# A change to a kernel

A Trainium2 kernel in raw Bass. Each change is traced through the code before it is run; then its result is given, and at the end why.

## The inputs

The reference program's inputs, by name, type and shape:

~~~text
x: float32 [3125, 256]
src: int32 [50000]
dst: int32 [50000]
edge_type_8: int32 [50000]
edge_weight: float32 [50000]
L0_gnn_weight: float32 [256, 256]
L0_gnn_bias: float32 [256]
L1_gnn_weight: float32 [8, 256, 256]
L1_gnn_bias: float32 [256]
~~~

## The kernel

This version passes the check below.

~~~python
import concourse.bass as bass
from concourse import mybir
from contextlib import ExitStack
def gnn_kernel(nc, x, src, dst, etype, ew, w0, b0, w1, b1, out):
    f32, i32 = mybir.dt.float32, mybir.dt.int32
    bf16, f16 = mybir.dt.bfloat16, mybir.dt.float16
    ALU = mybir.AluOpType
    ACT = mybir.ActivationFunctionType
    AX = mybir.AxisListType
    ds = bass.ds
    P = 128
    N, D = x.shape
    E = src.shape[0]
    R = w1.shape[0]
    KC = D // P
    NB = -(-N // P)
    NFULL = N // P
    NREST = N - NFULL * P
    NP = NB * P
    EP = 125
    EC = E // EP
    T = -(-E // P) + NB
    U = 16
    AHEAD = 8
    TI = T // U
    CI = EC // U
    assert EP * EC == E and TI * U == T and CI * U == EC and CI == NB and TI == CI + 1
    TU = 5
    assert NB % TU == 0 and D == KC * P and P == 128
    SR = 4
    G = 8
    RF = 4
    NSF = (5, 2)
    EPS = 1e-5
    KEY_LOW = 16
    table0 = nc.dram_tensor("table0", [NP, D], f32, kind="Internal").ap()
    table1 = nc.dram_tensor("table1", [R * NP, D], f32, kind="Internal").ap()
    tables = (table0, table1)
    ctx = ExitStack()
    with ctx:
        def sb(name, shape, dt=f32):
            return ctx.enter_context(nc.sbuf_tensor(name, shape, dt))
        def sem(name):
            return ctx.enter_context(nc.semaphore(name))
        iota_p = sb("iota_p", [P, P])
        iota_g16 = sb("iota_g16", [P, P, G], f16)
        iota_t16 = sb("iota_t16", [P, T], f16)
        part = sb("part", [P, 1])
        ident = sb("ident", [P, P])
        before = sb("before", [P, P])
        upto = sb("upto", [NB, NB])
        ones = sb("ones", [P, P])
        zeros16 = sb("zeros16", [P, T], bf16)
        bias0 = sb("bias0", [P, D])
        bias1 = sb("bias1", [P, D])
        w0_sb = sb("w0_sb", [P, KC, D])
        x_sb = sb("x_sb", [P, NB, D])
        x1_sb = sb("x1_sb", [P, NB, D])
        agg1 = x_sb
        st_sum = sb("st_sum", [P, NB])
        st_sq = sb("st_sq", [P, NB])
        st_mean = sb("st_mean", [P, NB])
        st_std = sb("st_std", [P, NB])
        rstd = sb("rstd", [P, NB])
        shift = sb("shift", [P, NB])
        bn6 = sb("bn6", [P, NB, 6])
        eps_t = sb("eps_t", [P, 1])
        h_ring = sb("h_ring", [P, TU, D])
        hT_ring = sb("hT_ring", [P, TU, KC, P])
        src_i = sb("src_i", [EP, EC], i32)
        dst_i = sb("dst_i", [EP, EC], i32)
        type_i = sb("type_i", [EP, EC], i32)
        ew_f = sb("ew_f", [EP, EC])
        ew16 = [sb(f"ew16_{i}", [EP, EC], bf16) for i in range(3)]
        tmp_i = sb("tmp_i", [EP, EC], i32)
        tmp_f = sb("tmp_f", [EP, EC])
        row_f = sb("row_f", [EP, EC])
        bucket = sb("bucket", [EP, EC], f16)
        key_hi = sb("key_hi", [EP, EC])
        key_lo = sb("key_lo", [EP, EC])
        hi16 = [sb(f"hi16_{i}", [EP, EC], f16) for i in range(2)]
        lo16 = [sb(f"lo16_{i}", [EP, EC], f16) for i in range(2)]
        pos_t = [sb(f"pos_t{i}", [EP, EC]) for i in range(2)]
        pos_p = [sb(f"pos_p{i}", [EP, EC], f16) for i in range(2)]
        mask_mem = sb("mask_mem", [P, NB * EC], bf16)
        mask = mask_mem[0:EP, :].rearrange("p (b c) -> p b c", b=NB)
        w1_sb = mask_mem[:, 0:2 * KC * R * D].bitcast(f32).rearrange("p (k r d) -> p k r d", k=KC, r=R)
        scan = sb("scan", [P, P * 80])
        scan3 = scan[0:EP, 0:NB * EC].rearrange("p (b c) -> p b c", b=NB)
        stage1 = scan[:, 0:TU * R * D].rearrange("p (u r d) -> p u r d", u=TU, r=R)
        row_tot = sb("row_tot", [EP, NB])
        tot_i = sb("tot_i", [P, NB], i32)
        tiles_f = sb("tiles_f", [P, NB])
        tile_end = sb("tile_end", [P, NB])
        offs = sb("offs", [P, NB])
        col_i = sb("col_i", [NB, 1], i32)
        col_f = sb("col_f", [NB, 1])
        col_end = sb("col_end", [NB, 1])
        ended = h_ring[0:NB, 1:TU, :].rearrange("p u d -> p (u d)")[:, 0:T]
        tile_off = [sb(f"tile_off{i}", [1, T], i32) for i in range(2)]
        oh_t = sb("oh_t", [EP, SR, T], bf16)
        oh_p = sb("oh_p", [EP, 2, P, G], f16)
        idx = [sb(f"idx{i}", [P, T], i32) for i in range(2)]
        local = [sb(f"local{i}", [P, T]) for i in range(2)]
        ew_s = sb("ew_s", [P, T])
        idx_ring = sb("idx_ring", [P, U], i32)
        rows = sb("rows", [P, U, D])
        oh_f = [sb(f"oh_f{k}", [EP, 2, P, G], f16)[:, :, :, :] for k in range(2)] + [
            rows[0:EP, 4 * k:4 * k + 4, :].bitcast(bf16).rearrange("p (r u) d -> p r (u d)", r=2)
            .rearrange("p r (m g) -> p r m g", g=G) for k in range(3)]
        oh_m = sb("oh_m", [P, U, P])
        free0 = oh_m[:, :, :].rearrange("p u m -> p (u m)")
        scratch = (free0, scan)
        bank = [ctx.enter_context(nc.psum_tensor(f"bank{i}", [P, 512], f32)) for i in range(8)]
        def transposed(u):
            return bank[(0, 1, 2, 5, 6)[u]][:, 0:D].rearrange("p (k n) -> p k n", k=KC)
        def table_bank(g):
            return bank[3 + g % 2]
        RANK = bank[7]
        MSG0, MSGN = 2, 4
        G1 = R // 2
        assert G1 == 4
        s_const = sem("s_const")
        s_ident = sem("s_ident")
        s_edges = sem("s_edges")
        s_x = sem("s_x")
        s_w = sem("s_w")
        s_bias = sem("s_bias")
        s_dve = sem("s_dve")
        s_act = sem("s_act")
        s_mask = sem("s_mask")
        s_scan = sem("s_scan")
        s_rowtot = [sem(f"s_rowtot{i}") for i in range(2)]
        s_total = [sem(f"s_total{i}") for i in range(2)]
        s_colend = [sem(f"s_colend{i}") for i in range(2)]
        s_colcum = [sem(f"s_colcum{i}") for i in range(2)]
        s_ended = [sem(f"s_ended{i}") for i in range(2)]
        s_tilerow = [sem(f"s_tilerow{i}") for i in range(2)]
        s_ohp = sem("s_ohp")
        s_sortready = sem("s_sortready")
        s_sortfree = sem("s_sortfree")
        s_sorted = [sem(f"s_sorted{i}") for i in range(2)]
        s_decoded = [sem(f"s_decoded{i}") for i in range(2)]
        s_stats = [sem(f"s_stats{i}") for i in range(2)]
        s_std = [sem(f"s_std{i}") for i in range(2)]
        s_norm = [sem(f"s_norm{i}") for i in range(2)]
        s_h = [sem(f"s_h{i}") for i in range(2)]
        s_tp = [sem(f"s_tp{i}") for i in range(2)]
        s_hT = [sem(f"s_hT{i}") for i in range(2)]
        s_mm = [sem(f"s_mm{i}") for i in range(2)]
        s_staged = [sem(f"s_staged{i}") for i in range(2)]
        s_stored0 = sem("s_stored0")
        s_stored1 = [sem(f"s_stored1_{u}") for u in range(TU)]
        s_bankfree = [sem(f"s_bankfree{i}") for i in range(2)]
        s_agg = [sem(f"s_agg{i}") for i in range(2)]
        s_idx = sem("s_idx")
        s_gather = [sem(f"s_gather{u}") for u in range(U)]
        s_ohm = sem("s_ohm")
        s_ohw = sem("s_ohw")
        s_msg = sem("s_msg")
        s_acc = sem("s_acc")
        s_final = sem("s_final")
        s_out = sem("s_out")
        s_place = sem("s_place")
        block = ctx.enter_context(nc.Block())
        @block.sync
        def _(sp):
            def edges(a):
                return a.rearrange("(p c) -> p c", p=EP)
            sp.dma_start(dst_i[:, :], edges(dst)).then_inc(s_edges, 16)
            sp.dma_start(src_i[:, :], edges(src)).then_inc(s_edges, 16)
            sp.dma_start(type_i[:, :], edges(etype)).then_inc(s_edges, 16)
            sp.dma_start(ew_f[:, :], edges(ew)).then_inc(s_edges, 16)
            sp.wait_ge(s_const, 2)
            sp.dma_start(x_sb[0:NREST, NFULL, :], x[NFULL * P:N, :]).then_inc(s_x, 16)
            sp.dma_start(x_sb[:, 0:NFULL, :],
                         x[0:NFULL * P, :].rearrange("(b p) d -> p b d", p=P)).then_inc(s_x, 16)
            sp.dma_start(w0_sb[:, :, :], w0.rearrange("(k p) d -> p k d", p=P)).then_inc(s_w, 16)
            sp.dma_start(bias0[:, :], b0.partition_broadcast(P)).then_inc(s_bias, 16)
            sp.dma_start(bias1[:, :], b1.partition_broadcast(P)).then_inc(s_bias, 16)
            with sp.Fori(0, NB) as b:
                sp.wait_ge(s_staged[0], b + 1)
                sp.dma_start(table0[ds(b * P, P), :], x1_sb[:, ds(b, 1), :]).then_inc(s_stored0, 16)
            sp.wait_ge(s_place, 1)
            for k in range(KC):
                sp.dma_start(w1_sb[:, k, :, :],
                             w1[:, k * P:(k + 1) * P, :].rearrange("r p d -> p r d")).then_inc(s_w, 16)
            table1_rows = table1.rearrange("(r n) d -> n r d", r=R)
            with sp.Fori(0, NB // TU) as i:
                for u in range(TU):
                    sp.wait_ge(s_bankfree[1], i * (TU * G1) + (u + 1) * G1)
                    sp.dma_start(table1_rows[ds(i * (TU * P) + u * P, P), :, :],
                                 stage1[:, u, :, :]).then_inc(s_stored1[u], 16)
            sp.wait_ge(s_final, 1)
            sp.dma_start(out[0:NFULL * P, :].rearrange("(b p) d -> p b d", p=P),
                         x1_sb[:, 0:NFULL, :]).then_inc(s_out, 16)
            sp.dma_start(out[NFULL * P:N, :], x1_sb[0:NREST, NFULL, :]).then_inc(s_out, 16)
            sp.wait_ge(s_out, 32)
        @block.gpsimd
        def _(pool):
            allow = dict(allow_small_or_imprecise_dtypes=True)
            nc.gpsimd.iota(iota_p[:, :], pattern=[[1, P]], base=0, channel_multiplier=0, **allow)
            nc.gpsimd.iota(iota_g16[:, :, :], pattern=[[1, P], [0, G]], base=0, channel_multiplier=0, **allow)
            nc.gpsimd.iota(iota_t16[:, :], pattern=[[1, T]], base=0, channel_multiplier=0, **allow)
            nc.gpsimd.iota(part[:, :], pattern=[[0, 1]], base=0, channel_multiplier=1, **allow)
            nc.gpsimd.memset(zeros16[:, :], 0.0)
            nc.gpsimd.memset(eps_t[:, :], EPS)
            nc.gpsimd.memset(ones[:, :], 1.0).then_inc(s_const, 1)
            nc.gpsimd.memset(x_sb[:, NFULL, :], 0.0).then_inc(s_const, 1)
            for layer in range(2):
                if layer == 0:
                    pool.wait_ge(s_stored0, 16 * NB)
                else:
                    for u in range(TU):
                        pool.wait_ge(s_stored1[u], 16 * (NB // TU))
                with pool.Fori(0, TI) as i:
                    for u in range(U):
                        if u % RF == 0:
                            pool.wait_ge(s_idx, i * (U // RF) + (u // RF + layer * (T // RF) + 1))
                            pool.nop(nofuse=True)
                        pool.indirect_dma_start(
                            out=rows[:, u, :], out_offset=None, in_=tables[layer][:, :],
                            in_offset=bass.IndirectOffsetOnAxis(ap=idx_ring[:, u:u + 1], axis=0),
                        ).then_inc(s_gather[u], 16)
        @block.scalar
        def _(act):
            steps = [0]
            def step(ins):
                steps[0] += 1
                ins.then_inc(s_act, 1)
                act.wait_ge(s_act, steps[0])
            act.wait_ge(s_x, 32)
            act.wait_ge(s_const, 2)
            with act.Fori(0, NB) as b:
                nc.scalar.activation(x1_sb[:, ds(b, 1), :], x_sb[:, ds(b, 1), :], ACT.Identity, scale=-1.0 / D,
                                     accum_out=st_mean[:, ds(b, 1)]).then_inc(s_stats[0], 1)
            act.wait_ge(s_stats[0], NB)
            with act.Fori(0, NB) as b:
                nc.scalar.activation(x1_sb[:, ds(b, 1), :], x_sb[:, ds(b, 1), :], ACT.Square,
                                     bias=st_mean[:, ds(b, 1)],
                                     accum_out=st_sq[:, ds(b, 1)]).then_inc(s_stats[0], 1)
            act.wait_ge(s_stats[0], 2 * NB)
            nc.scalar.activation(st_std[:, :], st_sq[:, :], ACT.Sqrt, bias=eps_t[:, 0:1],
                                 scale=1.0 / D).then_inc(s_std[0], 1)
            act.wait_ge(s_norm[0], 1)
            with act.Fori(0, NB) as b:
                nc.scalar.activation(h_ring[:, 0, :], x_sb[:, ds(b, 1), :], ACT.Relu, bias=shift[:, ds(b, 1)],
                                     scale=rstd[:, ds(b, 1)]).then_inc(s_h[0], 1)
                act.wait_ge(s_tp[0], b + 1)
                nc.scalar.activation(hT_ring[:, 0, :, :], transposed(3), ACT.Copy).then_inc(s_hT[0], 1)
                act.wait_ge(s_mm[0], b + 1)
                nc.scalar.activation(x1_sb[:, ds(b, 1), :], bank[6][:, 0:D], ACT.Copy).then_inc(s_staged[0], 1)
            def refill(layer, u, t):
                nc.scalar.activation(idx_ring[:, u:u + RF], idx[layer][:, ds(t, RF)], ACT.Copy).then_inc(s_idx, 1)
            def feed(layer, i, last):
                for u in range(U):
                    if layer == 0 and not (last and u + AHEAD >= U):
                        if u % AHEAD == 0:
                            act.wait_ge(s_ohm, i * (U // AHEAD) + (u // AHEAD + 2))
                        scaled((u + AHEAD) % U, i * U + (u + AHEAD))
                    if u % RF == RF - 1 and not last:
                        act.wait_ge(s_msg, i * U + (u + 1 + layer * T))
                        refill(layer, u + 1 - RF, i * U + (u + 1 - RF + U))
            def scaled(u, t):
                nc.scalar.activation(oh_m[:, u, :], oh_m[:, u, :], ACT.Copy,
                                     scale=ew_s[:, ds(t, 1)]).then_inc(s_ohw, 1)
            for layer in range(2):
                if layer == 1:
                    act.wait_ge(s_stats[1], 1)
                    nc.scalar.activation(st_std[:, :], st_sq[:, :], ACT.Sqrt, bias=eps_t[:, 0:1],
                                         scale=1.0 / D).then_inc(s_std[1], 1)
                    act.wait_ge(s_norm[1], 1)
                    for u in range(TU):
                        nc.scalar.activation(h_ring[:, u, :], x1_sb[:, u, :], ACT.Relu, bias=shift[:, u:u + 1],
                                             scale=rstd[:, u:u + 1]).then_inc(s_h[1], 1)
                    def hidden_group(i, last):
                        for u in range(TU):
                            act.wait_ge(s_tp[1], i * TU + (u + 1))
                            if not isinstance(i, int) or i > 0:
                                act.wait_ge(s_mm[1], i * (TU * G1) + (u + 1 - TU) * G1)
                            nc.scalar.activation(hT_ring[:, u, :, :], transposed(u),
                                                 ACT.Copy).then_inc(s_hT[1], 1)
                            if not last:
                                b = i * TU + (u + TU)
                                nc.scalar.activation(h_ring[:, u, :], x1_sb[:, ds(b, 1), :], ACT.Relu,
                                                     bias=shift[:, ds(b, 1)],
                                                     scale=rstd[:, ds(b, 1)]).then_inc(s_h[1], 1)
                    hidden_group(0, False)
                    with act.Fori(1, NB // TU - 1) as i:
                        hidden_group(i, False)
                    hidden_group(NB // TU - 1, True)
                act.wait_ge(s_decoded[layer], 1)
                if layer == 1:
                    act.wait_ge(s_msg, T)
                for u in range(0, U, RF):
                    refill(layer, u, u)
                if layer == 0:
                    act.wait_ge(s_ohm, 1)
                    for u in range(AHEAD):
                        scaled(u, u)
                with act.Fori(0, TI - 1) as i:
                    feed(layer, i, False)
                feed(layer, TI - 1, True)
        @block.vector
        def _(dve):
            steps = [0]
            def step(ins):
                steps[0] += 1
                ins.then_inc(s_dve, 1)
                dve.wait_ge(s_dve, steps[0])
            V = nc.vector
            dve.sem_inc(s_acc, 1)
            dve.wait_ge(s_const, 1)
            V.tensor_scalar(before[:, :], iota_p[:, :], part[:, 0:1], None, ALU.is_gt)
            V.tensor_scalar(upto[:, :], iota_p[0:NB, 0:NB], part[0:NB, 0:1], None, ALU.is_ge)
            step(V.tensor_scalar(ident[:, :], iota_p[:, :], part[:, 0:1], None, ALU.is_equal))
            V.sem_inc(s_ident, 1)
            def keys(layer):
                node, other = (dst_i, src_i) if layer == 0 else (src_i, dst_i)
                step(V.tensor_scalar(tmp_i[:, :], node[:, :], 7, None, ALU.logical_shift_right))
                step(V.tensor_copy(bucket[:, :], tmp_i[:, :]))
                step(V.tensor_scalar(tmp_i[:, :], node[:, :], P - 1, None, ALU.bitwise_and))
                step(V.tensor_copy(key_lo[:, :], tmp_i[:, :]))
                if layer == 0:
                    step(V.tensor_copy(row_f[:, :], other[:, :]))
                else:
                    step(V.tensor_copy(row_f[:, :], type_i[:, :]))
                    step(V.tensor_copy(tmp_f[:, :], other[:, :]))
                    step(V.scalar_tensor_tensor(row_f[:, :], row_f[:, :], float(NP), tmp_f[:, :],
                                                ALU.mult, ALU.add))
                step(V.tensor_copy(tmp_i[:, :], row_f[:, :]))
                step(V.tensor_scalar(tmp_i[:, :], tmp_i[:, :], 4, None, ALU.logical_shift_right))
                step(V.tensor_copy(key_hi[:, :], tmp_i[:, :]))
                step(V.scalar_tensor_tensor(tmp_f[:, :], key_hi[:, :], -float(KEY_LOW), row_f[:, :],
                                            ALU.mult, ALU.add))
                step(V.tensor_scalar(hi16[layer][:, :], key_hi[:, :], 1.0, None, ALU.add))
                step(V.scalar_tensor_tensor(lo16[layer][:, :], tmp_f[:, :], float(P), key_lo[:, :],
                                            ALU.mult, ALU.add))
            def masks(b):
                return V.tensor_scalar(mask[:, ds(b, 1), :], bucket[:, :], b_col(b), None, ALU.is_equal)
            def totals(layer):
                step(V.tensor_copy(row_tot[:, :], scan3[:, :, EC - 1]))
                V.sem_inc(s_rowtot[layer], 1)
                dve.wait_ge(s_total[layer], 1)
                step(V.tensor_scalar(tiles_f[:, :], RANK[:, 0:NB], float(P - 1), None, ALU.add))
                step(V.tensor_copy(tot_i[:, :], tiles_f[:, :]))
                step(V.tensor_scalar(tot_i[:, :], tot_i[:, :], 7, None, ALU.logical_shift_right))
                step(V.tensor_copy(tiles_f[:, :], tot_i[:, :]))
                step(V.tensor_tensor_scan(tile_end[:, :], tiles_f[:, :], tiles_f[:, :], 0.0,
                                          ALU.add, ALU.max))
                step(V.tensor_tensor(tile_end[:, :], tile_end[:, :], tiles_f[:, :], ALU.subtract))
                step(V.tensor_scalar(tile_end[:, :], tile_end[:, :], float(P), -1.0, ALU.mult, ALU.add))
                step(V.tensor_tensor(offs[0:EP, :], tile_end[0:EP, :], RANK[0:EP, 32:32 + NB], ALU.add))
                step(V.tensor_scalar(col_f[:, :], RANK[0:NB, 64:65], float(P - 1), None, ALU.add))
                step(V.tensor_copy(col_i[:, :], col_f[:, :]))
                step(V.tensor_scalar(col_i[:, :], col_i[:, :], 7, None, ALU.logical_shift_right))
                V.tensor_copy(col_f[:, :], col_i[:, :]).then_inc(s_colend[layer], 1)
                dve.wait_ge(s_colcum[layer], 1)
                step(V.tensor_copy(col_end[:, :], RANK[0:NB, 65:66]))
                V.tensor_scalar(ended, iota_t16[0:NB, :], col_end[:, 0:1], None,
                                ALU.is_ge).then_inc(s_ended[layer], 1)
                dve.wait_ge(s_tilerow[layer], 1)
                step(V.tensor_scalar(tile_off[layer][:, :], RANK[0:1, 0:T], float(NB - 1), float(D),
                                     ALU.min, ALU.mult))
            def place_block(b):
                return V.scalar_tensor_tensor(scan3[:, ds(b, 1), :], scan3[:, ds(b, 1), :], offs[0:EP, ds(b, 1)],
                                              mask[:, ds(b, 1), :], ALU.add, ALU.mult)
            def positions(layer):
                step(V.tensor_reduce(tmp_f[:, :], scan3.rearrange("p b c -> p c b"), AX.X, ALU.add))
                step(V.tensor_copy(tmp_i[:, :], tmp_f[:, :]))
                step(V.tensor_scalar(tmp_i[:, :], tmp_i[:, :], 7, None, ALU.logical_shift_right))
                step(V.tensor_copy(pos_t[layer][:, :], tmp_i[:, :]))
                step(V.scalar_tensor_tensor(pos_p[layer][:, :], pos_t[layer][:, :], -float(P), tmp_f[:, :],
                                            ALU.mult, ALU.add))
            b_tab = iota_p
            def b_col(b):
                return b_tab[0:EP, ds(b, 1)]
            def scan_block(b):
                m = mask[:, ds(b, 1), :].rearrange("p a c -> p (a c)")
                s = scan3[:, ds(b, 1), :].rearrange("p a c -> p (a c)")
                return V.tensor_tensor_scan(s, m, m, 0.0, ALU.add, ALU.max)
            def sort_fields(layer, i, u):
                c = i * U + u
                r = u // G % 2
                own = [EP, P, G]
                def cols(a):
                    return a[:, ds(c, G)].rearrange("p (m g) -> p m g", m=1).broadcast_to(own)
                V.tensor_tensor(oh_p[:, r, :, :], iota_g16[0:EP, :, :], cols(pos_p[layer]),
                                ALU.is_equal).then_inc(s_ohp, 1)
                dve.wait_ge(s_ohp, i * (U // G) + (u // G + 1 + layer * (EC // G)))
                for k, f in enumerate([hi16[layer], lo16[layer]] + (ew16 if layer == 0 else [])):
                    V.tensor_tensor(oh_f[k][:, r, :, :], oh_p[:, r, :, :], cols(f), ALU.mult)
            def sort_tile(layer, c, u, n1):
                dve.wait_ge(s_sortfree, n1)
                V.tensor_scalar(oh_t[:, u % SR, :], iota_t16[0:EP, :], pos_t[layer][:, ds(c, 1)], None,
                                ALU.is_equal).then_inc(s_sortready, 1)
            def decode(layer, bk):
                dve.wait_ge(s_sorted[layer], 1)
                dec_i, dec_j = (scratch[layer][:, k * T:(k + 1) * T].bitcast(i32) for k in (0, 1))
                dec_f, dec_g = (scratch[layer][:, k * T:(k + 1) * T] for k in (2, 3))
                step(V.tensor_copy(dec_i, bank[bk + 1][:, 0:T]))
                step(V.tensor_scalar(dec_j, dec_i, 7, None, ALU.logical_shift_right))
                step(V.tensor_copy(dec_f, dec_j))
                step(V.tensor_scalar(dec_j, dec_i, P - 1, None, ALU.bitwise_and))
                step(V.tensor_copy(local[layer][:, :], dec_j))
                step(V.scalar_tensor_tensor(dec_f, bank[bk][:, 0:T], float(KEY_LOW), dec_f,
                                            ALU.mult, ALU.add))
                step(V.tensor_scalar(dec_f, dec_f, -float(KEY_LOW), 0.0, ALU.add, ALU.max))
                step(V.tensor_scalar(dec_g, bank[bk][:, 0:T], 0.0, -2.0 * P, ALU.is_equal, ALU.mult))
                step(V.tensor_tensor(local[layer][:, :], local[layer][:, :], dec_g, ALU.add))
                if layer == 0:
                    step(V.tensor_copy(dec_g, bank[bk + 2][:, 0:T]))
                    step(V.tensor_tensor(dec_g, dec_g, bank[bk + 3][:, 0:T], ALU.add))
                    step(V.tensor_tensor(ew_s[:, :], dec_g, bank[bk + 4][:, 0:T], ALU.add))
                step(V.tensor_copy(idx[layer][:, :], dec_f))
                V.sem_inc(s_decoded[layer], 1)
            def one_hots(layer, t, u):
                own = [P, AHEAD, P]
                V.tensor_tensor(oh_m[:, u:u + AHEAD, :],
                                iota_p[:, :].rearrange("p (a m) -> p a m", a=1).broadcast_to(own),
                                local[layer][:, ds(t, AHEAD)].rearrange("p (a m) -> p a m", m=1).broadcast_to(own),
                                ALU.is_equal).then_inc(s_ohm, 1)
            dve.wait_ge(s_edges, 64)
            keys(0)
            step(V.tensor_copy(ew16[0][:, :], ew_f[:, :]))
            step(V.tensor_tensor(tmp_f[:, :], ew_f[:, :], ew16[0][:, :], ALU.subtract))
            step(V.tensor_copy(ew16[1][:, :], tmp_f[:, :]))
            step(V.tensor_tensor(ew16[2][:, :], tmp_f[:, :], ew16[1][:, :], ALU.subtract))
            with dve.Fori(0, NB) as b:
                masks(b).then_inc(s_mask, 1)
            dve.wait_ge(s_mask, NB)
            with dve.Fori(0, NB) as b:
                scan_block(b).then_inc(s_scan, 1)
            dve.wait_ge(s_scan, NB)
            totals(0)
            with dve.Fori(0, NB) as b:
                place_block(b).then_inc(s_scan, 1)
            dve.wait_ge(s_scan, 2 * NB)
            positions(0)
            dve.wait_ge(s_std[0], 1)
            step(V.reciprocal(rstd[:, :], st_std[:, :]))
            step(V.tensor_tensor(shift[:, :], st_mean[:, :], rstd[:, :], ALU.mult))
            V.sem_inc(s_norm[0], 1)
            keys(1)
            with dve.Fori(0, CI) as i:
                for u in range(U):
                    if u % G == 0:
                        sort_fields(0, i, u)
                    sort_tile(0, i * U + u, u, i * U + (u + 1))
                masks(i).then_inc(s_mask, 1)
                dve.wait_ge(s_mask, i + (NB + 1))
                scan_block(i).then_inc(s_scan, 1)
            dve.wait_ge(s_scan, 3 * NB)
            decode(0, 0)
            dve.wait_ge(s_x, 32)
            dve.wait_ge(s_bias, 32)
            dve.wait_ge(s_stored0, 16 * NB)
            V.tensor_tensor(x1_sb[:, :, :], x_sb[:, :, :],
                            bias0[:, :].rearrange("p (b d) -> p b d", b=1).broadcast_to([P, NB, D]), ALU.add)
            one_hots(0, 0, 0)
            totals(1)
            with dve.Fori(0, NB) as b:
                place_block(b).then_inc(s_scan, 1)
            dve.wait_ge(s_scan, 4 * NB)
            V.sem_inc(s_place, 1)
            positions(1)
            def accumulate(layer, t, u, n):
                acc = (x1_sb if layer == 0 else agg1)[:, :, :].rearrange("p b d -> p (b d)")
                off = dve.value_load(tile_off[layer][0:1, ds(t, 1)], min_val=0, max_val=(NB - 1) * D)
                dve.wait_ge(s_msg, n + 1)
                dve.wait_ge(s_acc, n + 1)
                V.tensor_tensor(acc[:, ds(off, D)], acc[:, ds(off, D)], bank[MSG0 + u % MSGN][:, 0:D],
                                ALU.add).then_inc(s_acc, 1)
            def message_group(layer, i, last, sort):
                for u in range(U):
                    t = i * U + u
                    n = i * U + (u + layer * T)
                    if sort and u % G == 0:
                        sort_fields(1, i, u)
                    if sort:
                        sort_tile(1, t, u, n + (EC + 1))
                    if u % AHEAD == 0 and not (last and u + AHEAD == U):
                        one_hots(layer, i * U + (u + AHEAD), (u + AHEAD) % U)
                    accumulate(layer, t, u, n)
            with dve.Fori(0, CI) as i:
                message_group(0, i, False, True)
            decode(1, 0)
            message_group(0, TI - 1, True, False)
            dve.wait_ge(s_acc, T + 1)
            with dve.Fori(0, NB) as b:
                V.bn_stats(bn6[:, ds(b, 1), :], x1_sb[:, ds(b, 1), :]).then_inc(s_agg[0], 1)
            dve.wait_ge(s_agg[0], NB)
            step(V.tensor_tensor(st_mean[:, :], bn6[:, :, 1], bn6[:, :, 4], ALU.add))
            step(V.tensor_tensor(st_sum[:, :], bn6[:, :, 1], bn6[:, :, 4], ALU.subtract))
            step(V.tensor_tensor(st_sum[:, :], st_sum[:, :], st_sum[:, :], ALU.mult))
            step(V.tensor_tensor(st_sq[:, :], bn6[:, :, 2], bn6[:, :, 5], ALU.add))
            step(V.scalar_tensor_tensor(st_sq[:, :], st_sum[:, :], D / 4.0, st_sq[:, :], ALU.mult, ALU.add))
            V.sem_inc(s_stats[1], 1)
            dve.wait_ge(s_std[1], 1)
            step(V.reciprocal(rstd[:, :], st_std[:, :]))
            step(V.scalar_tensor_tensor(shift[:, :], st_mean[:, :], -0.5, rstd[:, :], ALU.mult, ALU.mult))
            V.sem_inc(s_norm[1], 1)
            def stage_group(i, first):
                for u in range(TU):
                    if not first:
                        dve.wait_ge(s_stored1[u], i * 16)
                    for g in range(G1):
                        dve.wait_ge(s_mm[1], i * (TU * G1) + (u * G1 + g + 1))
                        last = V.tensor_copy(stage1[:, u, 2 * g:2 * g + 2, :].rearrange("p r d -> p (r d)"),
                                             table_bank(g)[:, :])
                        last.then_inc(s_bankfree[1], 1)
            V.tensor_copy(agg1[:, :, :],
                          bias1[:, :].rearrange("p (b d) -> p b d", b=1).broadcast_to([P, NB, D]))
            stage_group(0, True)
            with dve.Fori(1, NB // TU) as i:
                stage_group(i, False)
            one_hots(1, 0, 0)
            with dve.Fori(0, TI - 1) as i:
                message_group(1, i, False, False)
            message_group(1, TI - 1, True, False)
            dve.wait_ge(s_acc, 2 * T + 1)
            V.scalar_tensor_tensor(x1_sb[:, :, :], agg1[:, :, :], 0.0, x1_sb[:, :, :],
                                   ALU.max, ALU.add).then_inc(s_final, 1)
        @block.tensor
        def _(pe):
            TE = nc.tensor
            pe.sem_inc(s_sortfree, SR)
            def rank_products(layer):
                if layer == 0:
                    pe.wait_ge(s_const, 1)
                    pe.wait_ge(s_ident, 1)
                pe.wait_ge(s_rowtot[layer], 1)
                kw = dict(start=True, stop=True)
                TE.matmul(RANK[:, 0:NB], ones[0:EP, :], row_tot[:, :], **kw)
                TE.matmul(RANK[:, 32:32 + NB], before[0:EP, :], row_tot[:, :], **kw)
                TE.matmul(RANK[0:NB, 64:65], row_tot[:, :], ones[0:EP, 0:1], **kw).then_inc(s_total[layer], 1)
                pe.wait_ge(s_colend[layer], 1)
                TE.matmul(RANK[0:NB, 65:66], upto[:, :], col_f[:, :], **kw).then_inc(s_colcum[layer], 1)
                pe.wait_ge(s_ended[layer], 1)
                TE.matmul(RANK[0:1, 0:T], ones[0:NB, 0:1], ended, **kw).then_inc(s_tilerow[layer], 1)
            def transposes(i, u, first):
                pe.wait_ge(s_h[1], i * TU + (u + 1))
                if not first:
                    pe.wait_ge(s_hT[1], i * TU + (u + 1 - TU))
                for k in range(KC):
                    last = TE.transpose(transposed(u)[:, k, :], h_ring[:, u, k * P:(k + 1) * P], ident[:, :])
                last.then_inc(s_tp[1], 1)
            def table_rows(i, u, first):
                pe.wait_ge(s_hT[1], i * TU + (u + 1))
                for g in range(G1):
                    if not (first and u == 0 and g < 2):
                        pe.wait_ge(s_bankfree[1], i * (TU * G1) + (u * G1 + g + 1 - 2))
                    for k in range(KC):
                        last = TE.matmul(table_bank(g)[:, :], hT_ring[:, u, k, :],
                                         w1_sb[:, k, 2 * g:2 * g + 2, :].rearrange("p r d -> p (r d)"),
                                         start=(k == 0), stop=(k == KC - 1))
                    last.then_inc(s_mm[1], 1)
            def table():
                pe.wait_ge(s_w, 16 * (1 + KC))
                for u in range(TU):
                    transposes(0, u, True)
                for u in range(TU):
                    table_rows(0, u, True)
                    transposes(1, u, False)
                with pe.Fori(1, NB // TU - 1) as i:
                    for u in range(TU):
                        table_rows(i, u, False)
                        transposes(i + 1, u, False)
                for u in range(TU):
                    table_rows(NB // TU - 1, u, False)
            def sort_edges(layer, kind):
                for k in range(NSF[layer]):
                    last = TE.matmul(bank[k][:, 0:T], zeros16[0:EP, 0:P], zeros16[0:EP, :],
                                     start=(kind == "open"), stop=(kind == "close"))
                if kind == "close":
                    last.then_inc(s_sorted[layer], 1)
            def sort_tile(layer, u, n1):
                pe.wait_ge(s_sortready, n1)
                for k in range(NSF[layer]):
                    last = TE.matmul(bank[k][:, 0:T], oh_f[k][:, u // G % 2, :, u % G], oh_t[:, u % SR, :],
                                     start=False, stop=False)
                last.then_inc(s_sortfree, 1)
            def message(layer, i, u, first):
                n1 = i * U + (u + 1 + layer * T)
                if layer == 0:
                    pe.wait_ge(s_ohw, n1)
                else:
                    pe.wait_ge(s_ohm, i * (U // AHEAD) + (u // AHEAD + 1 + T // AHEAD))
                pe.wait_ge(s_gather[u], i * 16 + 16 * (1 + layer * TI))
                if not (first and u < MSGN and layer == 0):
                    pe.wait_ge(s_acc, i * U + (u + 2 - MSGN + layer * T))
                TE.matmul(bank[MSG0 + u % MSGN][:, 0:D], oh_m[:, u, :], rows[:, u, :],
                          start=True, stop=True).then_inc(s_msg, 1)
            rank_products(0)
            pe.wait_ge(s_w, 16)
            sort_edges(0, "open")
            with pe.Fori(0, CI) as i:
                for u in range(U):
                    sort_tile(0, u, i * U + (u + 1))
                    if u == 4:
                        pe.wait_ge(s_h[0], i + 1)
                        for k in range(KC):
                            last = TE.transpose(transposed(3)[:, k, :], h_ring[:, 0, k * P:(k + 1) * P],
                                                ident[:, :])
                        last.then_inc(s_tp[0], 1)
                    if u == 10:
                        pe.wait_ge(s_hT[0], i + 1)
                        for k in range(KC):
                            last = TE.matmul(bank[6][:, 0:D], hT_ring[:, 0, k, :], w0_sb[:, k, :],
                                             start=(k == 0), stop=(k == KC - 1))
                        last.then_inc(s_mm[0], 1)
            sort_edges(0, "close")
            rank_products(1)
            pe.wait_ge(s_decoded[0], 1)
            sort_edges(1, "open")
            def group(layer, i, first, sort):
                for u in range(U):
                    message(layer, i, u, first)
                    if sort:
                        sort_tile(1, u, i * U + (EC + u + 1))
            group(0, 0, True, True)
            with pe.Fori(1, CI) as i:
                group(0, i, False, True)
            sort_edges(1, "close")
            group(0, TI - 1, False, False)
            table()
            group(1, 0, True, False)
            with pe.Fori(1, TI) as i:
                group(1, i, False, False)
_INS = ['x', 'src', 'dst', 'edge_type_8', 'edge_weight', 'L0_gnn_weight', 'L0_gnn_bias', 'L1_gnn_weight', 'L1_gnn_bias']
_OUTS = [((3125, 256), 'float32')]
def kernel(**inputs):
    import numpy as _np
    import concourse.bacc as _bacc
    from concourse import mybir as _mybir
    from concourse.bass_utils import run_bass_kernel_spmd as _run
    nc = _bacc.Bacc("TRN2", target_bir_lowering=False, num_devices=1)
    arrays, args = {}, []
    for name in _INS:
        a = _np.ascontiguousarray(inputs[name])
        arrays[f"in_{name}_dram"] = a
        args.append(nc.dram_tensor(f"in_{name}_dram", a.shape, _mybir.dt.from_np(a.dtype), kind="ExternalInput").ap())
    for i, (shape, dtype) in enumerate(_OUTS):
        dt = _mybir.dt.from_np(_np.dtype(dtype))
        args.append(nc.dram_tensor(f"out_{i}_dram", shape, dt, kind="ExternalOutput").ap())
    gnn_kernel(nc, *args)
    r = _run(nc, [arrays], core_ids=[0])
    return r.results[0]["out_0_dram"]
~~~

## The check

Each version is built for the chip and then run in the instruction-level simulator with its race detector on. The run must end, and the outputs must be finite and agree with the reference within bounds. A version can fail by a data race, a semaphore race, a deadlock, NaN or inf, wrong values, a read of memory that it has not written, or a refusal by the build. The simulator fills memory that was never written with NaN and refuses most reads of bytes that still belong to an earlier tile.

## Change 1, to the kernel above

~~~diff
--- before.py
+++ after.py
@@ -27,8 +27,9 @@
     assert EP * EC == E and TI * U == T and CI * U == EC and CI == NB and TI == CI + 1
     TU = 5
     assert NB % TU == 0 and D == KC * P and P == 128
-    SR = 4
-    G = 8
+    SR = 8
+    G = 4
+    FR = 4
     RF = 4
     NSF = (5, 2)
     EPS = 1e-5
@@ -76,7 +77,6 @@
         tmp_f = sb("tmp_f", [EP, EC])
         row_f = sb("row_f", [EP, EC])
         bucket = sb("bucket", [EP, EC], f16)
-        key_hi = sb("key_hi", [EP, EC])
         key_lo = sb("key_lo", [EP, EC])
         hi16 = [sb(f"hi16_{i}", [EP, EC], f16) for i in range(2)]
         lo16 = [sb(f"lo16_{i}", [EP, EC], f16) for i in range(2)]
@@ -99,14 +99,14 @@
         ended = h_ring[0:NB, 1:TU, :].rearrange("p u d -> p (u d)")[:, 0:T]
         tile_off = [sb(f"tile_off{i}", [1, T], i32) for i in range(2)]
         oh_t = sb("oh_t", [EP, SR, T], bf16)
-        oh_p = sb("oh_p", [EP, 2, P, G], f16)
+        oh_p = sb("oh_p", [EP, FR, P, G], f16)
         idx = [sb(f"idx{i}", [P, T], i32) for i in range(2)]
         local = [sb(f"local{i}", [P, T]) for i in range(2)]
         ew_s = sb("ew_s", [P, T])
         idx_ring = sb("idx_ring", [P, U], i32)
         rows = sb("rows", [P, U, D])
-        oh_f = [sb(f"oh_f{k}", [EP, 2, P, G], f16)[:, :, :, :] for k in range(2)] + [
-            rows[0:EP, 4 * k:4 * k + 4, :].bitcast(bf16).rearrange("p (r u) d -> p r (u d)", r=2)
+        oh_f = [sb(f"oh_f{k}", [EP, FR, P, G], f16)[:, :, :, :] for k in range(2)] + [
+            rows[0:EP, 4 * k:4 * k + 4, :].bitcast(bf16).rearrange("p (r u) d -> p r (u d)", r=FR)
             .rearrange("p r (m g) -> p r m g", g=G) for k in range(3)]
         oh_m = sb("oh_m", [P, U, P])
         free0 = oh_m[:, :, :].rearrange("p u m -> p (u m)")
@@ -316,6 +316,7 @@
             step(V.tensor_scalar(ident[:, :], iota_p[:, :], part[:, 0:1], None, ALU.is_equal))
             V.sem_inc(s_ident, 1)
             def keys(layer):
+                key_hi = pos_t[layer]
                 node, other = (dst_i, src_i) if layer == 0 else (src_i, dst_i)
                 step(V.tensor_scalar(tmp_i[:, :], node[:, :], 7, None, ALU.logical_shift_right))
                 step(V.tensor_copy(bucket[:, :], tmp_i[:, :]))
@@ -381,7 +382,7 @@
                 return V.tensor_tensor_scan(s, m, m, 0.0, ALU.add, ALU.max)
             def sort_fields(layer, i, u):
                 c = i * U + u
-                r = u // G % 2
+                r = u // G % FR
                 own = [EP, P, G]
                 def cols(a):
                     return a[:, ds(c, G)].rearrange("p (m g) -> p m g", m=1).broadcast_to(own)
@@ -577,7 +578,7 @@
             def sort_tile(layer, u, n1):
                 pe.wait_ge(s_sortready, n1)
                 for k in range(NSF[layer]):
-                    last = TE.matmul(bank[k][:, 0:T], oh_f[k][:, u // G % 2, :, u % G], oh_t[:, u % SR, :],
+                    last = TE.matmul(bank[k][:, 0:T], oh_f[k][:, u // G % FR, :, u % G], oh_t[:, u % SR, :],
                                      start=False, stop=False)
                 last.then_inc(s_sortfree, 1)
             def message(layer, i, u, first):
~~~

### Trace

1. The hunks, in order.
   - Constants: `SR` 4→8, `G` 8→4, new `FR = 4`. They touch `oh_t`, `oh_p`, `oh_f`, `iota_g16`, and the counts of `s_sortfree` and `s_ohp`.
   - The buffer `key_hi` is removed.
   - `oh_p` becomes `[EP, FR, P, G]`; `oh_f[0:2]` take that shape, and `oh_f[2:5]`, carved out of `rows`, use `r=FR`.
   - `keys` aliases `key_hi = pos_t[layer]`.
   - `sort_fields` picks slot `u // G % FR`; PE `sort_tile` reads `oh_f[k][:, u // G % FR, :, u % G]`.

2. Sizes. NB = 25 from N = 3125 and D = 256. `CI == NB` gives EC = 400 and E = 50000. T = 391 + 25 = 416, TI = 26, U = 16. A trip holds U//G = 4 groups, which take slots 0, 1, 2, 3 once each. U % SR = 0, so `u % SR` continues across trips.

3. Does the view in `rows` still have the right shape? `rows[0:EP, 4k:4k+4, :]` in bf16 is 4 rows of 512 elements. With r=4, u is 1 and each slot is 512 = 128 × 4 = P·G elements. Three such fields occupy rows 0 to 11 of 16. `rearrange("p r (m g) -> p r m g", g=G)` yields `[EP, 4, 128, 4]`, the same as `oh_f[0]`. The PE operand `[:, r, :, u % G]` steps 4 elements along the free dimension, with partitions in dim 0. That is legal.

4. Can DVE overwrite an `oh_f` slot that PE still reads? `sort_fields` itself has no wait on PE. In layer 0 the nearest earlier wait on PE is `dve.wait_ge(s_sortfree, n1)` in tile c-1, with n1 = c. The counter starts at 8 through `pe.sem_inc(s_sortfree, SR)`, so c means that c-8 tiles are finished, 0 to c-9.
   - c = 16 (i=1, u=0): slot 0 held tiles 0 to 3. Tile 15 waited for 16, so tiles 0 to 7 are finished.
   - c = 204 (i=12, u=12): slot 3 held tiles 188 to 191; tiles through 195 are finished.
   - c = 396 (i=24, u=12): slot 3 held 380 to 383; tiles through 387 are finished.

   The margin is four tiles. The `s_sortfree` increment sits on the tile's last matmul, and the Trainium skill's TensorE page says that MATMULs complete in program order, so the count covers every field of the tile.

5. Can `oh_t` be overwritten early? Tile c waits for c+1, so c-7 tiles are finished, which includes tile c-8, the previous occupant of slot c % 8. At c = 8 the wait is 9 and tile 0 is finished. At c = 399 it is 400 and tile 391 is finished. For c = 0 to 7 the initial 8 suffices. Closed exactly.

6. The layer change. DVE's layer 1 wait is `n + (EC + 1)` = 401 + t. At t = 0 this needs 393 finished tiles, and `decode(0, 0)` has already waited for `s_sorted[0]`, which follows all 400. At t = 8 it needs 401 finished, which includes layer 1 tile 0. At t = 399 it needs 792, so layer 1 tile 391 is finished. Fields at c = 16 of layer 1 follow a wait of 416, hence 8 finished layer 1 tiles, against the 4 needed. PE's wait `i*U + (EC + u + 1)` contains no changed constant.

7. `s_ohp`. The wait is `i*4 + (u//4 + 1 + layer*100)`. First group: 1. i=12, u=8: 51. Last of layer 0: 96 + 4 = 100. First of layer 1: 101; last: 200. One increment is issued per group, 100 per layer, immediately before each wait. It orders the `oh_p` write before the field products. Each `oh_p` slot now returns after four groups, and three intervening groups' waits on the same engine separate its old readers from the new write. Nothing hangs or undershoots here.

8. Does PE see completed fields? The products have no increment of their own; the following `oh_t` write increments `s_sortready`, later on the same DVE queue. With G = 4 that pair occurs at u = 0, 4, 8, 12, and the order within it is fields first, then tile. The skill calls this queue strict FIFO, and its warning about same-engine stale reads concerns a DVE consumer. The fields' readers are on PE, behind the count. `oh_p`, the one buffer DVE both writes and reads here, has the explicit wait of step 7.

9. Does the aliased `key_hi` destroy live positions? `keys(0)` writes `pos_t[0]`, reads it for `tmp_f` and `hi16[0]`, and finishes before `positions(0)` writes real values. `keys(1)` runs after `positions(0)` but uses `pos_t[1]`; layer 0's `sort_tile` reads only `pos_t[0]`. `positions(1)` then rewrites `pos_t[1]` in full before layer 1 tiles. Each key operation goes through `step`, which waits. Both buffers are f32 `[EP, EC]`, and no other line names `key_hi`.

10. Does the `rows` overlay meet gathers? Layer 0 gathers need `s_idx`, which ACT raises only after `s_decoded[0]`, itself after `s_sorted[0]`. Layer 1 sorts only `hi16` and `lo16`, with `NSF[1]` = 2, outside `rows`. Closed.

11. Deadlock. DVE may now lead by 8 tiles instead of 4. In a fused trip PE does message u and then sort tile u, while DVE publishes sort tile u before its accumulate wait. More credit delays no publication, and the smaller groups add no wait on PE.

12. SBUF. `oh_t` grows by 3328 bytes, `iota_g16` shrinks by 1024, `key_hi` frees 1600: net +704. The full sum: constants through `zeros16` 4840; biases and `w0_sb` 4096; `x_sb`, `x1_sb` 51200; statistics 1204; `h_ring`, `hT_ring` 10240; edge inputs 6400; `ew16` 2400; `tmp_i`, `tmp_f`, `row_f` 4800; `bucket`, `key_lo` 2400; `hi16`, `lo16`, `pos_t`, `pos_p` 8000; `mask_mem` 20000; `scan` 40960; small totals 512; `tile_off` 3328; `oh_t` 6656; `oh_p` 4096; `idx`, `local`, `ew_s` 8320; `idx_ring` 64; `rows` 16384; `oh_f` 8192; `oh_m` 8192. Total 212284 bytes. The skill's SBUF page gives about 208 KiB usable, 212992. If each tensor were rounded to 32 bytes, about 484 bytes would be added: 212768. It fits narrowly; the allocator's exact rounding is not printed.

13. Weighing. No race, lost count or clobbered buffer was found. The riskiest new access is the field write into a reused `oh_f` slot, and `dve.wait_ge(s_sortfree, n1)` in the preceding tile closes it with four tiles to spare. The remaining doubt is a few hundred bytes of SBUF. The forecast is a pass.

Verdict before the run: it passes the check (chance of passing: 87 in 100).

### Result

The version passed the check.

## Why change 1 passed

A near version failed with a data race:

~~~text
RaceCondition: Single-core race (core 0)
WRITE(oh_f0) without proper synchronization with prior op READ(oh_f0) which is PE instruction #11, but this WRITE is only synchronized with PE instructions through #5.
Prior Instruction I-2974 :  PE Matmult wait:S[s_sortready]>=R[PE_tmp_2971] out=[dt.float32@bank0_set:[[512, 128], [1, 416]]] in=[dt.bfloat16@oh_t_set:[[3328, 125], [1, 416]], dt.float16@oh_f0_set:[[1024, 125], [4, 128]]] start_tensor_calc=False stop_tensor_calc=False tile_size=(128, 128) tile_position=(0, 0) 
[cut]
~~~

From that version to this one:

~~~diff
--- before.py
+++ after.py
@@ -30,4 +30,5 @@
     SR = 8
     G = 4
+    FR = 4
     RF = 4
     NSF = (5, 2)
@@ -77,5 +78,4 @@
         row_f = sb("row_f", [EP, EC])
         bucket = sb("bucket", [EP, EC], f16)
-        key_hi = sb("key_hi", [EP, EC])
         key_lo = sb("key_lo", [EP, EC])
         hi16 = [sb(f"hi16_{i}", [EP, EC], f16) for i in range(2)]
@@ -100,5 +100,5 @@
         tile_off = [sb(f"tile_off{i}", [1, T], i32) for i in range(2)]
         oh_t = sb("oh_t", [EP, SR, T], bf16)
-        oh_p = sb("oh_p", [EP, 2, P, G], f16)
+        oh_p = sb("oh_p", [EP, FR, P, G], f16)
         idx = [sb(f"idx{i}", [P, T], i32) for i in range(2)]
         local = [sb(f"local{i}", [P, T]) for i in range(2)]
@@ -106,6 +106,6 @@
         idx_ring = sb("idx_ring", [P, U], i32)
         rows = sb("rows", [P, U, D])
-        oh_f = [sb(f"oh_f{k}", [EP, 2, P, G], f16)[:, :, :, :] for k in range(2)] + [
-            rows[0:EP, 2 * k:2 * k + 2, :].bitcast(bf16).rearrange("p (r u) d -> p r (u d)", r=2)
+        oh_f = [sb(f"oh_f{k}", [EP, FR, P, G], f16)[:, :, :, :] for k in range(2)] + [
+            rows[0:EP, 4 * k:4 * k + 4, :].bitcast(bf16).rearrange("p (r u) d -> p r (u d)", r=FR)
             .rearrange("p r (m g) -> p r m g", g=G) for k in range(3)]
         oh_m = sb("oh_m", [P, U, P])
@@ -317,4 +317,5 @@
             V.sem_inc(s_ident, 1)
             def keys(layer):
+                key_hi = pos_t[layer]
                 node, other = (dst_i, src_i) if layer == 0 else (src_i, dst_i)
                 step(V.tensor_scalar(tmp_i[:, :], node[:, :], 7, None, ALU.logical_shift_right))
@@ -382,5 +383,5 @@
             def sort_fields(layer, i, u):
                 c = i * U + u
-                r = u // G % 2
+                r = u // G % FR
                 own = [EP, P, G]
                 def cols(a):
@@ -578,5 +579,5 @@
                 pe.wait_ge(s_sortready, n1)
                 for k in range(NSF[layer]):
-                    last = TE.matmul(bank[k][:, 0:T], oh_f[k][:, u // G % 2, :, u % G], oh_t[:, u % SR, :],
+                    last = TE.matmul(bank[k][:, 0:T], oh_f[k][:, u // G % FR, :, u % G], oh_t[:, u % SR, :],
                                      start=False, stop=False)
                 last.then_inc(s_sortfree, 1)
~~~

The delicate place is the reuse of an `oh_f` slot. `sort_fields` has no wait on PE of its own; in layer 0 its only protection is the previous tile's `dve.wait_ge(s_sortfree, n1)`. With `SR = 8`, that wait at tile c-1 has value c, so tiles 0 to c-9 are finished when the fields for c are written.

With `r = u // G % FR`, `FR = 4` and `G = 4`, a slot returns after 16 tiles. At c = 16, slot 0 held tiles 0 to 3, and tiles 0 to 7 are finished: four to spare.

The near version has the same `SR = 8` and `G = 4` but `r = u // G % 2`, so a slot returns after 8 tiles. At c = 8, slot 0 held tiles 0 to 3, yet the last wait, 8, is met by the initial credit alone: no sort tile need be finished. That agrees with the message, a WRITE of `oh_f0` unordered against a PE READ of it, "only synchronized with PE instructions through #5"; which tile #11 belongs to is likely an early one, since the message does not say.

The rule comes from the code: slots times `G` must be at least `SR + G`, here 16 against 12; the near version has 8 against 12. The kernel before the change had 16 against 12 with `SR = 4`, `G = 8`.

On a chip. No chip run of this version is shown, and a pass in the simulator leaves that open.

The trace in hindsight. The forecast was right. Step 4 decided it: the previous tile's `s_sortfree` wait covers tiles through c-9, against a last reader at c-13. Its cases c = 16, 204 and 396 recount correctly, as do steps 5 to 7.

One step leaves out a premise. Step 7 says "three intervening groups' waits on the same engine separate its old readers from the new write". Those waits are on `s_ohp`, which only the `oh_p` writes increment; the field products that read `oh_p` increment nothing. The words still hold: each later group's `oh_p` write stands behind the old products on DVE's own queue, which the skill calls strict FIFO, so the wait for that write covers them, as the `oh_t` increment covers the fields in step 8.

The result settles step 12's doubt: the build found room. It also settles the `key_hi` alias and the reshaped `rows` view for the simulator.

To carry over. When a ring's reuse is guarded only by another ring's credit, recount both after changing either depth or the group size: a field slot must return no sooner than `SR + G` tiles, because the wait before the write belongs to the previous tile.
